# Schedule of the Pool engine's bias add relative to its normalised-input products in the fused two-layer tile pipeline

A Trainium2 kernel in raw Bass, reviewed for correctness before it was run.

## The reference

~~~python
import numpy as np
import jax
import jax.numpy as jnp
def _softmax(x, axis=-1):
    return jax.nn.softmax(x, axis=axis)
def _gelu(x):
    return jax.nn.gelu(x, approximate=True)
def _silu(x):
    return jax.nn.silu(x)
def _sigmoid(x):
    return jax.nn.sigmoid(x)
def _layernorm(x, axis=-1, eps=1e-05):
    m = jnp.mean(x, axis=axis, keepdims=True)
    v = jnp.var(x, axis=axis, keepdims=True)
    return (x - m) / jnp.sqrt(v + eps)
def _scatter_add(tgt, idx, src, axis=0):
    return tgt.at[idx].add(src)
def _segment_sum(src, seg, n):
    return jax.ops.segment_sum(src, seg, n)
kernel_name = 'mk_cond_seq_d2_seqx_r4_6b415d'
def setup_inputs(seed: int=0):
    np.random.seed(seed)
    _w = jnp.asarray
    def _rec_inputs():
        import jax
        import jax.numpy as jnp
        _rk = jax.random.key(seed)
        x = -0.0003929 + 0.9999 * jax.random.normal(jax.random.fold_in(_rk, 1), (32, 64, 256), jnp.float32)
        _lenS = 64 - jax.random.randint(jax.random.fold_in(_rk, 7), (32,), 0, max(1, 64 // 4) + 1, jnp.int32)
        _lenS2 = 64 - jax.random.randint(jax.random.fold_in(_rk, 8), (32,), 0, max(1, 64 // 4) + 1, jnp.int32)
        cond_256 = -0.0209273 + 1.04763 * jax.random.normal(jax.random.fold_in(_rk, 11), (32, 64), jnp.float32)
        return (x, cond_256)
    x, cond_256 = _rec_inputs()
    def _L0_cond_setup():
        import jax, jax.numpy as jnp
        import numpy as np
        EPS = 1e-06
        def act_quant(x):
            scale = 127.0 / jnp.clip(jnp.max(jnp.abs(x), axis=-1, keepdims=True), 1e-05, None)
            return jnp.clip(jnp.round(x * scale), -128.0, 127.0) / scale
        def weight_quant(w):
            scale = 1.0 / jnp.clip(jnp.mean(jnp.abs(w)), 1e-05, None)
            return jnp.clip(jnp.round(w * scale), -1.0, 1.0) / scale
        key = jax.random.key(seed)
        k0, k1, k2, k3, k4 = jax.random.split(key, 5)
        B, S, D, FF, C = (4, 1024, 256, 1024, 64)
        return {'x': jax.random.normal(k0, (B, S, D), jnp.float32), 'cond': jax.random.normal(k1, (B, C), jnp.float32), 'norm_w': jax.random.normal(k2, (D, C), jnp.float32) * 0.02, 'up_w': jax.random.normal(k3, (2 * FF, D), jnp.float32) * 0.02, 'down_w': jax.random.normal(k4, (D, FF), jnp.float32) * 0.02}
    _L0_cond_all = _L0_cond_setup()
    _L0_cond_in = {k: v for k, v in _L0_cond_all.items() if k in ('norm_w', 'up_w', 'down_w')}
    del _L0_cond_all
    def _L1_cond_setup():
        import jax, jax.numpy as jnp
        import numpy as np
        DIM = 256
        BN = 128
        H = 64
        DELTA_SCALE = 0.1
        key = jax.random.key(seed)
        ks = jax.random.split(key, 10)
        B, L = (16, 512)
        def init(k, shape, fan_in):
            bound = 1.0 / np.sqrt(fan_in)
            return jax.random.uniform(k, shape, jnp.float32, -bound, bound)
        return {'x': jax.random.normal(ks[0], (B, L, DIM), jnp.float32), 'h_lang': jax.random.normal(ks[1], (B, H), jnp.float32), 'Wd': init(ks[2], (BN, DIM), DIM), 'bd': init(ks[3], (BN,), DIM), 'Wu': init(ks[4], (DIM, BN), BN), 'bu': init(ks[5], (DIM,), BN), 'Wdd': init(ks[6], (BN * DIM, H), H), 'bdd': init(ks[7], (BN * DIM,), H), 'Wdu': init(ks[8], (DIM * BN, H), H), 'bdu': init(ks[9], (DIM * BN,), H)}
    _L1_cond_all = _L1_cond_setup()
    _L1_cond_in = {k: v for k, v in _L1_cond_all.items() if k in ('Wd', 'bd', 'Wu', 'bu', 'Wdd', 'bdd', 'Wdu', 'bdu')}
    del _L1_cond_all
    return {'x': x, 'cond_256': cond_256, 'L0_cond_norm_w': _L0_cond_in['norm_w'], 'L0_cond_up_w': _L0_cond_in['up_w'], 'L0_cond_down_w': _L0_cond_in['down_w'], 'L1_cond_Wd': _L1_cond_in['Wd'], 'L1_cond_bd': _L1_cond_in['bd'], 'L1_cond_Wu': _L1_cond_in['Wu'], 'L1_cond_bu': _L1_cond_in['bu'], 'L1_cond_Wdd': _L1_cond_in['Wdd'], 'L1_cond_bdd': _L1_cond_in['bdd'], 'L1_cond_Wdu': _L1_cond_in['Wdu'], 'L1_cond_bdu': _L1_cond_in['bdu']}
def reference(x, cond_256, L0_cond_norm_w, L0_cond_up_w, L0_cond_down_w, L1_cond_Wd, L1_cond_bd, L1_cond_Wu, L1_cond_bu, L1_cond_Wdd, L1_cond_bdd, L1_cond_Wdu, L1_cond_bdu):
    import jax
    import jax.numpy as jnp
    def _L0_cond_ref(x, cond, norm_w, up_w, down_w):
        import jax, jax.numpy as jnp
        import numpy as np
        EPS = 1e-06
        def act_quant(x):
            scale = 127.0 / jnp.clip(jnp.max(jnp.abs(x), axis=-1, keepdims=True), 1e-05, None)
            return jnp.clip(jnp.round(x * scale), -128.0, 127.0) / scale
        def weight_quant(w):
            scale = 1.0 / jnp.clip(jnp.mean(jnp.abs(w)), 1e-05, None)
            return jnp.clip(jnp.round(w * scale), -1.0, 1.0) / scale
        scale = cond @ norm_w.T + 1.0
        ms = jnp.mean(x * x, axis=-1, keepdims=True)
        h = x * (scale[:, None, :] * jax.lax.rsqrt(ms + EPS))
        u = h @ up_w.T
        val, gate = jnp.split(u, 2, axis=-1)
        h = val * jax.nn.gelu(gate, approximate=False)
        hq = h + jax.lax.stop_gradient(act_quant(h) - h)
        wq = down_w + jax.lax.stop_gradient(weight_quant(down_w) - down_w)
        y = hq @ wq.T
        return y + x
    def _L1_cond_ref(x, h_lang, Wd, bd, Wu, bu, Wdd, bdd, Wdu, bdu):
        import jax, jax.numpy as jnp
        import numpy as np
        DIM = 256
        BN = 128
        H = 64
        DELTA_SCALE = 0.1
        B, L, D = x.shape
        dWd = ((h_lang @ Wdd.T + bdd) * DELTA_SCALE).reshape(B, BN, D)
        dWu = ((h_lang @ Wdu.T + bdu) * DELTA_SCALE).reshape(B, D, BN)
        Wd_b = Wd + dWd
        Wu_b = Wu + dWu
        down = jax.nn.relu(jnp.einsum('bld,bnd->bln', x, Wd_b) + bd)
        up = jnp.einsum('bln,bdn->bld', down, Wu_b) + bu
        return x + up
    x = _L0_cond_ref(x, cond_256, L0_cond_norm_w, L0_cond_up_w, L0_cond_down_w)
    x = _L1_cond_ref(x, cond_256, L1_cond_Wd, L1_cond_bd, L1_cond_Wu, L1_cond_bu, L1_cond_Wdd, L1_cond_bdd, L1_cond_Wdu, L1_cond_bdu)
    return x
_drawn_inputs = setup_inputs
def setup_inputs(seed=0):
    import zlib
    import numpy as np
    out = dict(_drawn_inputs(seed))
    spreads = {}
    factors = {'L0_cond_norm_w': 8.0, 'L1_cond_bd': 3.17}
    for name, (base, spread) in spreads.items():
        noise = np.random.default_rng([zlib.crc32(name.encode()), seed]).standard_normal(out[name].shape)
        drawn = base * np.exp(spread * noise) if base else spread * noise
        out[name] = jnp.asarray(drawn.astype(out[name].dtype))
    for name, factor in factors.items():
        out[name] = (out[name] * factor).astype(out[name].dtype)
    return out
~~~

## The kernel before

This version deadlocked:

~~~text
DeadlockException: Deadlock detected!
simulate(): machine quiescent with 6 timeline(s) still parked — deadlock:
  core 0 I-1030: parked on SemWait { wait: SyncWait { sync_type: semaphore, id: 135, ant_name: Some("s_xr"), wait_mode: sem_ge_imm, wait_value: Some(3), wait_reg: None }, receive_overhead_ns: 12 }
  core 0 I-154: parked on SemWait { wait: SyncWait { sync_type: semaphore, id: 152, ant_name: Some("s_x1"), wait_mode: sem_ge_imm, wait_value: Some(1), wait_reg: None }, receive_overhead_ns: 35 }
  core 0 I-156: parked on DeviceAcquire { device: Engine { engine: Pool, component: WAIT_STAGE }, role: OTHER, parts: DeviceParts { mask: 65535, mode: 0 } }
  core 0 I-1610: parked on SemWait { wait: SyncWait { sync_type: semaphore, id: 156, ant_name: Some("s_tr_d"), wait_mode: sem_ge_reg, wait_value: None, wait_reg: Some("SP_tmp_76") }, receive_overhead_ns: 0 }
  core 0 I-291: parked on SemWait { wait: SyncWait { sync_type: semaphore, id: 137, ant_name: Some("s_hT32"), wait_mode: sem_ge_imm, wait_value: Some(3), wait_reg: None }, receive_overhead_ns: 4 }
  core 0 I-557: parked on SemWait { wait: SyncWait { sync_type: semaphore, id: 136, ant_name: Some("s_xT_ps"), wait_mode: sem_ge_imm, wait_value: Some(3), wait_reg: None }, receive_overhead_ns: 11 }
  Core 0: PL waits for DVE, DVE waits for PE, PE waits for PL.
  The program has branches, so an instruction said to be still to come may never run.
[cut]
~~~

~~~python
import concourse.bass as bass
from concourse import mybir
from contextlib import ExitStack
def build_program(nc, x, cond, norm_w, up_w, down_w, Wd, bd, Wu, bu, Wdd, bdd, Wdu, bdu, out):
    fp32, fp32r, bf16 = mybir.dt.float32, mybir.dt.float32r, mybir.dt.bfloat16
    ALU, ACT, AX = mybir.AluOpType, mybir.ActivationFunctionType, mybir.AxisListType
    P = 128
    B, L, D = x.shape
    H = cond.shape[1]
    F = down_w.shape[1]
    N = Wd.shape[0]
    T = B * L // P
    BT = P // L
    KD = D // P
    KF = F // P
    FC = 512
    CH = F // FC
    G = P // 32
    HH = H // 32
    ND = N // T
    NU = D // T
    EPS, DELTA_SCALE, QMAX = 1e-6, 0.1, 127.0
    ROUND = 1.5 * 2.0 ** 23
    assert (P, B, L, D, H, F, N) == (128, 32, 64, 256, 64, 1024, 128)
    x_rows = x.rearrange("(t a) l d -> (a l) t d", a=BT)
    out_rows = out.rearrange("(t a) l d -> (a l) t d", a=BT)
    wdd_v = Wdd.rearrange("(c q p r) h -> c p q (r h)", q=ND // G, p=P, r=D // 32)
    wdu_v = Wdu.rearrange("(c q p r) h -> c p q (r h)", q=NU // G, p=P, r=N // 32)
    ctx = ExitStack()
    with ctx:
        def sb(name, shape, dt=fp32):
            return ctx.enter_context(nc.sbuf_tensor(name, shape, dt))
        def pb(name, shape, dt=fp32):
            return ctx.enter_context(nc.psum_tensor(name, shape, dt))
        def sem(name):
            return ctx.enter_context(nc.semaphore(name))
        ident = sb("ident", [P, P])
        ident16 = sb("ident16", [P, P], bf16)
        ones = sb("ones", [P, P])
        x_sb = sb("x_sb", [P, T * D])
        x1b = x_sb
        x1T = sb("x1T", [P, T * KD * P])
        upT_hi = sb("upT_hi", [P, KD, 2 * F], fp32r)
        upT_lo = sb("upT_lo", [P, KD, 2 * F], fp32r)
        wqT = sb("wqT", [P, KF, D], bf16)
        WdT = sb("WdT", [P, KD, B, N])
        WuT = sb("WuT", [P, B, D])
        base_d = sb("base_d", [P, KD, N])
        base_u = sb("base_u", [P, D])
        nat_d = sb("nat_d", [P, 2, ND * D * H // P])
        nat_u = sb("nat_u", [P, 2, NU * N * H // P])
        tr_d = sb("tr_d", [P, HH, ND // G, D])
        tr_u = sb("tr_u", [P, HH, NU // G, N])
        cdiag = sb("cdiag", [P, HH, G, B])
        cond4 = sb("cond4", [P, H])
        cond4T = sb("cond4T", [P, HH, B])
        cT = sb("cT", [H, B])
        normT = sb("normT", [H, D])
        norm_sb = sb("norm_sb", [P, KD, H])
        scaleT = sb("scaleT", [P, KD, B])
        bd_sb = sb("bd_sb", [P, 1])
        bu_sb = sb("bu_sb", [P, D])
        sumsq = sb("sumsq", [P, T])
        var = sb("var", [P, T])
        root = sb("root", [P, T])
        rms = sb("rms", [P, T])
        newton = sb("newton", [P, T])
        wabs = sb("wabs", [P, 1])
        wmean = sb("wmean", [P, 1])
        wscale = sb("wscale", [P, 1])
        xr = [sb(f"xr{u}", [P, D]) for u in range(2)]
        hT32 = sb("hT32", [P, KD, P])
        hT_hi = [sb(f"hT_hi{u}", [P, KD, P], fp32r) for u in range(2)]
        hT_lo = [sb(f"hT_lo{u}", [P, KD, P], fp32r) for u in range(2)]
        gel = sb("gel", [P, CH, FC])
        hid = sb("hid", [P, F])
        hidr = sb("hidr", [P, F])
        q16 = [sb(f"q16_{u}", [P, F], bf16) for u in range(2)]
        qT = [sb(f"qT{u}", [P, KF, P], bf16) for u in range(2)]
        amax = sb("amax", [P, 1])
        step = [sb(f"step{u}", [P, 1]) for u in range(2)]
        istep = sb("istep", [P, 1])
        ystep = [sb(f"ystep{u}", [P, 1]) for u in range(2)]
        x1 = [sb(f"x1_{u}", [P, D]) for u in range(2)]
        dn = [sb(f"dn{u}", [P, P]) for u in range(2)]
        up_nat = WuT[:, :, :].rearrange("p b d -> p (b d)")[:, 0:2 * F * D // P].rearrange("p (k d) -> p k d", d=D)
        down_nat = WdT[:, 0, :, :].rearrange("p b n -> p (b n)")[:, 0:KD * F].rearrange("p (k f) -> p k f", f=F)
        down_cut = WdT[:, 1, :, :].rearrange("p b n -> p (b n)")[:, 0:KD * F].rearrange("p (k f) -> p k f", f=F)
        down16 = x1T[:, 0:KD * F // 2].bitcast(bf16).rearrange("p (k f) -> p k f", f=F)
        spare = WuT[:, :, :].rearrange("p b d -> p (b d)")[:, 2 * F * D // P:2 * F * D // P + 5 * D]
        junk = spare[:, 0:D]
        wd_nat = spare[:, D:2 * D]
        bdd_nat = spare[:, 2 * D:3 * D]
        wu_nat = spare[:, 3 * D:4 * D].rearrange("p (k n) -> p k n", n=N)
        bdu_nat = spare[:, 4 * D:5 * D].rearrange("p (k n) -> p k n", n=N)
        val_ps = [pb(f"val_ps{c}", [P, FC]) for c in range(CH)]
        gate_ps = [pb(f"gate_ps{c}", [P, FC]) for c in range(CH)]
        q_ps = pb("q_ps", [P, KF, P], bf16)
        y_ps = pb("y_ps", [P, 512])
        t_ps = pb("t_ps", [P, 512])
        gen_ps = pb("gen_ps", [P, 512])
        wq_ps2 = y_ps[:, :].bitcast(bf16).rearrange("p (k m) -> p k m", m=P)
        dn_ps = val_ps
        up_ps = gate_ps
        s_cond_in = sem("s_cond_in")
        s_bias_in = sem("s_bias_in")
        s_base_in = sem("s_base_in")
        s_x_in = sem("s_x_in")
        s_up_in = [sem(f"s_up_in{k}") for k in range(2)]
        s_down_in = sem("s_down_in")
        s_wdd_in = [sem(f"s_wdd_in{u}") for u in range(2)]
        s_wdu_in = [sem(f"s_wdu_in{u}") for u in range(2)]
        s_ident = sem("s_ident")
        s_pool = sem("s_pool")
        s_dve = sem("s_dve")
        s_cn_T = sem("s_cn_T")
        s_cn_sb = sem("s_cn_sb")
        s_scale_ps = sem("s_scale_ps")
        s_scale = sem("s_scale")
        s_sumsq = sem("s_sumsq")
        s_var = sem("s_var")
        s_root = sem("s_root")
        s_rms = sem("s_rms")
        s_upT_ps = sem("s_upT_ps")
        s_upT_hi = sem("s_upT_hi")
        s_upT_lo = sem("s_upT_lo")
        s_wabs = sem("s_wabs")
        s_wsum = sem("s_wsum")
        s_wscale = sem("s_wscale")
        s_down16 = sem("s_down16")
        s_wqT_ps = sem("s_wqT_ps")
        s_wqT = sem("s_wqT")
        s_base = sem("s_base")
        s_baseT_ps = sem("s_baseT_ps")
        s_baseT = sem("s_baseT")
        s_cdiag = sem("s_cdiag")
        s_xr = sem("s_xr")
        s_xT_ps = sem("s_xT_ps")
        s_hT32 = sem("s_hT32")
        s_hT_hi = sem("s_hT_hi")
        s_hT_lo = sem("s_hT_lo")
        s_u = sem("s_u")
        s_gel = sem("s_gel")
        s_hid = sem("s_hid")
        s_amax = sem("s_amax")
        s_step = sem("s_step")
        s_istep = sem("s_istep")
        s_ystep = sem("s_ystep")
        s_hidr = sem("s_hidr")
        s_q = sem("s_q")
        s_qT_ps = sem("s_qT_ps")
        s_qT = sem("s_qT")
        s_y = sem("s_y")
        s_x1 = sem("s_x1")
        s_x1b = sem("s_x1b")
        s_x1T_ps = sem("s_x1T_ps")
        s_x1T = sem("s_x1T")
        s_tr_d = sem("s_tr_d")
        s_tr_u = sem("s_tr_u")
        s_gd_ps = sem("s_gd_ps")
        s_gu_ps = sem("s_gu_ps")
        s_gd = sem("s_gd")
        s_gu = sem("s_gu")
        s_dn_ps = sem("s_dn_ps")
        s_dn = sem("s_dn")
        s_up_ps = sem("s_up_ps")
        s_fin = sem("s_fin")
        s_out = sem("s_out")
        UPG = 4
        UPN = 2 * F // P * KD // UPG
        block = ctx.enter_context(nc.Block())
        def over_tiles(engine, tile):
            for t in range(2):
                tile(t, t, t == 0, False)
            with engine.Fori(2, T - 2, 2) as i:
                for u in range(2):
                    tile(i + u, u, False, False)
            for t in range(T - 2, T):
                tile(t, t % 2, False, t == T - 1)
        @block.sync
        def _(sp):
            for g in range(G):
                sp.dma_start(cond4[32 * g:32 * g + 32, :], cond).then_inc(s_cond_in, 16)
            sp.dma_start(norm_sb[:, :, :], norm_w.rearrange("(k p) h -> p k h", p=P)).then_inc(s_cond_in, 16)
            sp.dma_start(x_sb[:, :].rearrange("p (t d) -> p t d", d=D), x_rows).then_inc(s_x_in, 16)
            up_v = up_w.rearrange("(k p) d -> p k d", p=P)
            half = F // P
            for k in range(2):
                sp.dma_start(up_nat[:, half * k:half * k + half, :],
                             up_v[:, half * k:half * k + half, :]).then_inc(s_up_in[k], 16)
            sp.dma_start(down_nat, down_w.rearrange("(k p) f -> p k f", p=P)).then_inc(s_down_in, 16)
            sp.dma_start(bd_sb[:, :], bd[:, None]).then_inc(s_bias_in, 16)
            sp.dma_start(bu_sb[:, :], bu[None, :].to_broadcast((P, D))).then_inc(s_bias_in, 16)
            sp.dma_start(wd_nat, Wd).then_inc(s_base_in, 16)
            sp.dma_start(bdd_nat, bdd.rearrange("(n d) -> n d", d=D)).then_inc(s_base_in, 16)
            sp.dma_start(wu_nat, Wu.rearrange("(k p) n -> p k n", p=P)).then_inc(s_base_in, 16)
            sp.dma_start(bdu_nat, bdu.rearrange("(k p n) -> p k n", p=P, n=N)).then_inc(s_base_in, 16)
            def chunk(t, u, first, last):
                if not (isinstance(t, int) and t < 2):
                    sp.wait_ge(s_tr_d, t - 1)
                sp.dma_start(nat_d[:, u, :].rearrange("p (q m) -> p q m", q=ND // G),
                             wdd_v[t]).then_inc(s_wdd_in[u], 16)
                if not (isinstance(t, int) and t < 2):
                    sp.wait_ge(s_tr_u, t - 1)
                sp.dma_start(nat_u[:, u, :].rearrange("p (q m) -> p q m", q=NU // G),
                             wdu_v[t]).then_inc(s_wdu_in[u], 16)
            over_tiles(sp, chunk)
            for t in range(T):
                sp.wait_ge(s_fin, t + 1)
                sp.dma_start(out_rows[:, t, :], x1b[:, t * D:t * D + D]).then_inc(s_out, 16)
            sp.wait_ge(s_out, 16 * T)
        @block.gpsimd
        def _(pool):
            nc.gpsimd.memset(ones[:, :], 1.0).then_inc(s_pool, 1)
            nc.gpsimd.memset(cdiag[:, :, :, :], 0.0).then_inc(s_cdiag, 1)
            pool.wait_ge(s_pool, 1)
            nc.gpsimd.affine_select(out=ident[:, :], in_=ones[:, :], compare_op=ALU.is_equal, fill=0.0,
                                    base=0, pattern=[[-1, P]], channel_multiplier=1).then_inc(s_ident, 1)
            pool.wait_ge(s_ident, 1)
            nc.gpsimd.tensor_copy(ident16[:, :], ident[:, :]).then_inc(s_ident, 1)
            def tile(t, u, first, last):
                pool.wait_ge(s_rms, 1)
                if not (isinstance(t, int) and t < 2):
                    pool.wait_ge(s_xT_ps, t - 1)
                nc.gpsimd.tensor_tensor(xr[u][:, :], x_sb[:, bass.ds(t * D, D)],
                                        rms[:, bass.ds(t, 1)].to_broadcast((P, D)), ALU.mult).then_inc(s_xr, 1)
                if not first:
                    add_bu(t - 1, 1 - u)
            def add_bu(t, u):
                pool.wait_ge(s_bias_in, 16 * 2)
                pool.wait_ge(s_x1, t + 1)
                nc.gpsimd.tensor_tensor(x1b[:, bass.ds(t * D, D)], x1[u][:, :], bu_sb[:, :],
                                        ALU.add).then_inc(s_x1b, 1)
            pool.wait_ge(s_x_in, 16)
            over_tiles(pool, tile)
            add_bu(T - 1, 1)
        @block.scalar
        def _(act):
            act.wait_ge(s_x_in, 16)
            for t in range(T):
                if t:
                    act.wait_ge(s_sumsq, t)
                nc.scalar.activation(junk, x_sb[:, t * D:t * D + D], ACT.Square,
                                     accum_out=sumsq[:, t:t + 1]).then_inc(s_sumsq, 1)
            act.wait_ge(s_var, 1)
            nc.scalar.activation(root[:, :], var[:, :], ACT.Sqrt).then_inc(s_root, 1)
            for k in range(UPN):
                act.wait_ge(s_upT_ps, k + 1)
                kd, blk = k % KD, k // KD * UPG
                nc.scalar.activation(upT_hi[:, kd, blk * P:(blk + UPG) * P], val_ps[k % 2][:, :],
                                     ACT.Copy).then_inc(s_upT_hi, 1)
            def hT_high(t, u):
                act.wait_ge(s_hT32, t + 1)
                if not (isinstance(t, int) and t < 2):
                    act.wait_ge(s_u, CH * (t - 1))
                nc.scalar.activation(hT_hi[u][:, :, :], hT32[:, :, :], ACT.Copy).then_inc(s_hT_hi, 1)
            def gelu(t, c, first):
                act.wait_ge(s_u, CH * t + c + 1)
                if not first:
                    act.wait_ge(s_hid, CH * (t - 1) + c + 1)
                nc.scalar.activation(gel[:, c, :], gate_ps[c][:, :], ACT.Gelu).then_inc(s_gel, 1)
            def copy_qT(t, u):
                act.wait_ge(s_qT_ps, t + 1)
                if not (isinstance(t, int) and t < 2):
                    act.wait_ge(s_y, t - 1)
                nc.scalar.activation(qT[u][:, :, :], q_ps[:, :, :], ACT.Copy).then_inc(s_qT, 1)
            def copy_x1T(t):
                act.wait_ge(s_x1T_ps, t + 1)
                nc.scalar.activation(x1T[:, bass.ds(t * KD * P, KD * P)], t_ps[:, 0:KD * P],
                                     ACT.Copy).then_inc(s_x1T, 1)
            hT_high(0, 0)
            for k in range(KD):
                act.wait_ge(s_wqT_ps, k + 1)
                nc.scalar.activation(wqT[:, :, k * P:(k + 1) * P], (q_ps if k == 0 else wq_ps2)[:, :, :],
                                     ACT.Copy).then_inc(s_wqT, 1)
            def tile(t, u, first, last):
                gelu(t, 0, first)
                if not first:
                    copy_qT(t - 1, 1 - u)
                if not last:
                    hT_high(t + 1, 1 - u)
                gelu(t, 1, first)
                act.wait_ge(s_istep, t + 1)
                if not first:
                    act.wait_ge(s_q, t)
                nc.scalar.activation(hidr[:, :], hid[:, :], ACT.Copy, scale=istep[:, :],
                                     bias=ROUND).then_inc(s_hidr, 1)
                if not first:
                    copy_x1T(t - 1)
            over_tiles(act, tile)
            copy_qT(T - 1, 1)
            copy_x1T(T - 1)
            act.wait_ge(s_bias_in, 16 * 2)
            def relu(t, u, first, last):
                act.wait_ge(s_dn_ps, t + 1)
                if not (isinstance(t, int) and t < 2):
                    act.wait_ge(s_up_ps, t - 1)
                nc.scalar.activation(dn[u][:, :], dn_ps[u][:, 0:P], ACT.Relu, bias=bd_sb[:, :]).then_inc(s_dn, 1)
            over_tiles(act, relu)
        @block.vector
        def _(dve):
            chain = [0]
            def link(ins):
                chain[0] += 1
                ins.then_inc(s_dve, 1)
                dve.wait_ge(s_dve, chain[0])
            dve.wait_ge(s_cond_in, 16 * 5)
            link(nc.vector.transpose(cond4T[:, :, :], cond4[:, :].rearrange("p (k h) -> p k h", h=32)))
            dve.wait_ge(s_cdiag, 1)
            for g in range(G):
                q = slice(32 * g, 32 * g + 32)
                nc.vector.tensor_scalar(cdiag[q, :, g, :], cond4T[q, :, :], DELTA_SCALE, None,
                                        ALU.mult).then_inc(s_cdiag, 1)
            dve.wait_ge(s_cn_T, 1)
            nc.vector.tensor_copy(cT[:, :], y_ps[0:H, 0:B])
            nc.vector.tensor_copy(normT[:, :], y_ps[0:H, P:P + D]).then_inc(s_cn_sb, 1)
            dve.wait_ge(s_scale_ps, 1)
            nc.vector.tensor_scalar(scaleT[:, :, :], t_ps[:, 0:KD * B].rearrange("p (k b) -> p k b", b=B), 1.0,
                                    None, ALU.add).then_inc(s_scale, 1)
            dve.wait_ge(s_sumsq, T)
            nc.vector.tensor_scalar(var[:, :], sumsq[:, :], 1.0 / D, EPS, ALU.mult, ALU.add).then_inc(s_var, 1)
            dve.wait_ge(s_var, 1)
            dve.wait_ge(s_root, 1)
            link(nc.vector.reciprocal(rms[:, :], root[:, :]))
            link(nc.vector.tensor_tensor(newton[:, :], rms[:, :], rms[:, :], ALU.mult))
            link(nc.vector.tensor_tensor(newton[:, :], newton[:, :], var[:, :], ALU.mult))
            link(nc.vector.tensor_scalar(newton[:, :], newton[:, :], -0.5, 1.5, ALU.mult, ALU.add))
            nc.vector.tensor_tensor(rms[:, :], rms[:, :], newton[:, :], ALU.mult).then_inc(s_rms, 1)
            def hT_scale(t):
                dve.wait_ge(s_xT_ps, t + 1)
                if not (isinstance(t, int) and t < 1):
                    dve.wait_ge(s_hT_lo, t)
                    dve.wait_ge(s_hT_hi, t)
                nc.vector.tensor_tensor(
                    hT32[:, :, :].rearrange("p k (a l) -> p k a l", a=BT),
                    t_ps[:, 0:KD * P].rearrange("p (k a l) -> p k a l", k=KD, a=BT),
                    scaleT[:, :, bass.ds(t * BT, BT)].unsqueeze(3).to_broadcast((P, KD, BT, L)),
                    ALU.mult).then_inc(s_hT32, 1)
            def hT_low(t, u):
                dve.wait_ge(s_hT_hi, t + 1)
                if not (isinstance(t, int) and t < 2):
                    dve.wait_ge(s_u, CH * (t - 1))
                nc.vector.tensor_tensor(hT_lo[u][:, :, :], hT32[:, :, :], hT_hi[u][:, :, :].bitcast(fp32),
                                        ALU.subtract).then_inc(s_hT_lo, 1)
            def transpose_d(t, u, first):
                dve.wait_ge(s_wdd_in[u], 16 * slot_count(t, u))
                if not first:
                    dve.wait_ge(s_gd_ps, t)
                for k in range(HH):
                    src = nat_d[:, u, :].rearrange("p (q r k h) -> p k q r h", k=HH, h=32, q=ND // G)
                    dst = tr_d[:, k, :, :].rearrange("p q (l r) -> p q r l", l=32)
                    for_q = nc.vector.transpose(dst, src[:, k])
                for_q.then_inc(s_tr_d, 1)
            def transpose_u(t, u, first):
                dve.wait_ge(s_wdu_in[u], 16 * slot_count(t, u))
                if not first:
                    dve.wait_ge(s_gu_ps, t)
                for k in range(HH):
                    src = nat_u[:, u, :].rearrange("p (q r k h) -> p k q r h", k=HH, h=32, q=NU // G)
                    dst = tr_u[:, k, :, :].rearrange("p q (l r) -> p q r l", l=32)
                    last = nc.vector.transpose(dst, src[:, k])
                last.then_inc(s_tr_u, 1)
            def slot_count(t, u):
                return t // 2 + 1 if isinstance(t, int) else HALF[0] + 1
            def weights_d(t):
                dve.wait_ge(s_gd_ps, t + 1)
                nc.vector.tensor_tensor(
                    WdT[:, :, :, bass.ds(t * ND, ND)].rearrange("p k b n -> p k n b"),
                    gen_ps[:, :].rearrange("p (k n b) -> p k n b", k=KD, b=B),
                    base_d[:, :, bass.ds(t * ND, ND)].unsqueeze(3).to_broadcast((P, KD, ND, B)),
                    ALU.add).then_inc(s_gd, 1)
            def weights_u(t):
                dve.wait_ge(s_gu_ps, t + 1)
                nc.vector.tensor_tensor(
                    WuT[:, :, bass.ds(t * NU, NU)].rearrange("p b d -> p d b"),
                    gen_ps[:, :].rearrange("p (d b) -> p d b", b=B),
                    base_u[:, bass.ds(t * NU, NU)].unsqueeze(2).to_broadcast((P, NU, B)),
                    ALU.add).then_inc(s_gu, 1)
            def hidden(t, c, first):
                dve.wait_ge(s_gel, CH * t + c + 1)
                if not first and c == 0:
                    dve.wait_ge(s_hidr, t)
                nc.vector.tensor_tensor(hid[:, c * FC:c * FC + FC], val_ps[c][:, :], gel[:, c, :],
                                        ALU.mult).then_inc(s_hid, 1)
            def residual(t, u):
                dve.wait_ge(s_y, t + 1)
                dve.wait_ge(s_ystep, t + 1)
                if not (isinstance(t, int) and t < 2):
                    dve.wait_ge(s_x1T_ps, t - 1)
                    dve.wait_ge(s_x1b, t - 1)
                nc.vector.scalar_tensor_tensor(x1[u][:, :], y_ps[:, 0:D], ystep[u][:, :],
                                               x_sb[:, bass.ds(t * D, D)], ALU.mult, ALU.add).then_inc(s_x1, 1)
            for k in range(UPN):
                kd, blk = k % KD, k // KD * UPG
                dve.wait_ge(s_upT_hi, k + 1)
                nc.vector.tensor_tensor(upT_lo[:, kd, blk * P:(blk + UPG) * P], val_ps[k % 2][:, :],
                                        upT_hi[:, kd, blk * P:(blk + UPG) * P].bitcast(fp32),
                                        ALU.subtract).then_inc(s_upT_lo, 1)
            hT_scale(0)
            hT_low(0, 0)
            transpose_d(0, 0, True)
            transpose_u(0, 0, True)
            dve.wait_ge(s_down_in, 16)
            nc.vector.tensor_reduce(wabs[:, :], down_nat, AX.XY, ALU.add,
                                    apply_absolute_value=True).then_inc(s_wabs, 1)
            dve.wait_ge(s_wsum, 1)
            link(nc.vector.tensor_scalar(wmean[:, :], y_ps[:, 0:1], 1.0 / (D * F), 1e-5, ALU.mult, ALU.max))
            link(nc.vector.reciprocal(wscale[:, :], wmean[:, :]))
            link(nc.vector.tensor_scalar(down_cut, down_nat, wscale[:, :], 1.0, ALU.mult, ALU.min))
            link(nc.vector.tensor_scalar(down_cut, down_cut, -1.0, ROUND, ALU.max, ALU.add))
            nc.vector.tensor_scalar(down16, down_cut, -ROUND, None, ALU.add).then_inc(s_down16, 1)
            dve.wait_ge(s_base_in, 64)
            nc.vector.scalar_tensor_tensor(wd_nat, bdd_nat, DELTA_SCALE, wd_nat, ALU.mult, ALU.add)
            nc.vector.scalar_tensor_tensor(wu_nat, bdu_nat, DELTA_SCALE, wu_nat, ALU.mult, ALU.add).then_inc(s_base, 1)
            dve.wait_ge(s_baseT_ps, 1)
            nc.vector.tensor_copy(base_d[:, :, :].rearrange("p k n -> p (k n)"), gen_ps[:, 0:KD * N])
            nc.vector.tensor_copy(base_u[:, :], gen_ps[:, KD * N:KD * N + D]).then_inc(s_baseT, 1)
            dve.wait_ge(s_baseT, 1)
            HALF = [None]
            def tile(t, u, first, last):
                hidden(t, 0, first)
                if not last:
                    hT_scale(t + 1)
                weights_d(t)
                if not last:
                    hT_low(t + 1, 1 - u)
                    transpose_d(t + 1, 1 - u, False)
                hidden(t, 1, first)
                if not first:
                    residual(t - 1, 1 - u)
                dve.wait_ge(s_hid, CH * (t + 1))
                nc.vector.tensor_reduce(amax[:, :], hid[:, :], AX.X, ALU.max,
                                        apply_absolute_value=True).then_inc(s_amax, 1)
                dve.wait_ge(s_amax, t + 1)
                nc.vector.tensor_scalar(step[u][:, :], amax[:, :], 1e-5, 1.0 / QMAX, ALU.max,
                                        ALU.mult).then_inc(s_step, 1)
                dve.wait_ge(s_step, t + 1)
                nc.vector.reciprocal(istep[:, :], step[u][:, :]).then_inc(s_istep, 1)
                nc.vector.tensor_tensor(ystep[u][:, :], step[u][:, :], wmean[:, :], ALU.mult).then_inc(s_ystep, 1)
                weights_u(t)
                dve.wait_ge(s_hidr, t + 1)
                if not (isinstance(t, int) and t < 2):
                    dve.wait_ge(s_qT_ps, t - 1)
                nc.vector.tensor_scalar(q16[u][:, :], hidr[:, :], -ROUND, QMAX, ALU.add,
                                        ALU.min).then_inc(s_q, 1)
                if not last:
                    transpose_u(t + 1, 1 - u, False)
            for t in range(2):
                tile(t, t, t == 0, False)
            with dve.Fori(2, T - 2, 2) as i:
                for u in range(2):
                    HALF[0] = (i + u + 1) // 2
                    tile(i + u, u, False, False)
            for t in range(T - 2, T):
                tile(t, t % 2, False, t == T - 1)
            residual(T - 1, 1)
            def finish(t, u, first, last):
                dve.wait_ge(s_up_ps, t + 1)
                dve.wait_ge(s_x1b, t + 1)
                nc.vector.tensor_tensor(x1b[:, bass.ds(t * D, D)], up_ps[u][:, 0:D], x1b[:, bass.ds(t * D, D)],
                                        ALU.add).then_inc(s_fin, 1)
            over_tiles(dve, finish)
        @block.tensor
        def _(pe):
            pe.wait_ge(s_ident, 2)
            pe.wait_ge(s_cond_in, 16 * 5)
            nc.tensor.transpose(y_ps[0:H, 0:B], cond4[0:B, :], ident[0:B, 0:B])
            for k in range(KD):
                last = nc.tensor.transpose(y_ps[0:H, P + k * P:2 * P + k * P], norm_sb[:, k, :], ident[:, :])
            last.then_inc(s_cn_T, 1)
            pe.wait_ge(s_cn_sb, 1)
            for k in range(KD):
                last = nc.tensor.matmul(t_ps[:, k * B:k * B + B], normT[:, k * P:k * P + P], cT[:, :],
                                        start=True, stop=True)
            last.then_inc(s_scale_ps, 1)
            for k in range(UPN):
                kd, blk = k % KD, k // KD * UPG
                pe.wait_ge(s_up_in[blk // (F // P)], 16)
                if k >= 2:
                    pe.wait_ge(s_upT_lo, k - 1)
                for j in range(UPG):
                    last = nc.tensor.transpose(val_ps[k % 2][:, j * P:j * P + P],
                                               up_nat[:, blk + j, kd * P:kd * P + P], ident[:, :])
                last.then_inc(s_upT_ps, 1)
            def transpose_x(t, u):
                pe.wait_ge(s_xr, t + 1)
                if isinstance(t, int) and t == 0:
                    pe.wait_ge(s_scale, 1)
                elif not (isinstance(t, int) and t < 3):
                    pe.wait_ge(s_x1T, t - 2)
                    pe.wait_ge(s_hT32, t)
                else:
                    pe.wait_ge(s_hT32, t)
                for k in range(KD):
                    last = nc.tensor.transpose(t_ps[:, k * P:k * P + P], xr[u][:, k * P:k * P + P], ident[:, :])
                last.then_inc(s_xT_ps, 1)
            def up(t, u, c, first):
                if first and c == 0:
                    pe.wait_ge(s_upT_lo, UPN)
                if not first:
                    pe.wait_ge(s_hid, CH * (t - 1) + c + 1)
                if c == 0:
                    pe.wait_ge(s_hT_lo, t + 1)
                for ps, col in ((gate_ps[c], F + c * FC), (val_ps[c], c * FC)):
                    terms = [(a, w, k) for k in range(KD)
                             for a, w in ((hT_hi, upT_hi), (hT_hi, upT_lo), (hT_lo, upT_hi))]
                    for n, (a, w, k) in enumerate(terms):
                        last = nc.tensor.matmul(ps[:, :], a[u][:, k, :], w[:, k, col:col + FC],
                                                start=n == 0, stop=n == len(terms) - 1)
                last.then_inc(s_u, 1)
            def transpose_q(t, u):
                pe.wait_ge(s_q, t + 1)
                if isinstance(t, int) and t == 0:
                    pe.wait_ge(s_wqT, KD)
                else:
                    pe.wait_ge(s_qT, t)
                for k in range(KF):
                    last = nc.tensor.transpose(q_ps[:, k, :], q16[u][:, k * P:k * P + P], ident16[:, :])
                last.then_inc(s_qT_ps, 1)
            def down(t, u):
                pe.wait_ge(s_qT, t + 1)
                if not (isinstance(t, int) and t < 1):
                    pe.wait_ge(s_x1, t)
                for k in range(KF):
                    last = nc.tensor.matmul(y_ps[:, 0:D], qT[u][:, k, :], wqT[:, k, :],
                                            start=k == 0, stop=k == KF - 1)
                last.then_inc(s_y, 1)
            def generate_d(t, first):
                pe.wait_ge(s_tr_d, t + 1)
                if first:
                    pe.wait_ge(s_baseT, 1)
                else:
                    pe.wait_ge(s_gu, t)
                for kd in range(KD):
                    for q in range(ND // G):
                        at = (kd * (ND // G) + q) * P
                        for k in range(HH):
                            last = nc.tensor.matmul(gen_ps[:, at:at + P], tr_d[:, k, q, kd * P:kd * P + P],
                                                    cdiag[:, k, :, :].rearrange("p g b -> p (g b)"),
                                                    start=k == 0, stop=k == HH - 1)
                last.then_inc(s_gd_ps, 1)
            def generate_u(t):
                pe.wait_ge(s_tr_u, t + 1)
                pe.wait_ge(s_gd, t + 1)
                for q in range(NU // G):
                    for k in range(HH):
                        last = nc.tensor.matmul(gen_ps[:, q * P:q * P + P], tr_u[:, k, q, :],
                                                cdiag[:, k, :, :].rearrange("p g b -> p (g b)"),
                                                start=k == 0, stop=k == HH - 1)
                last.then_inc(s_gu_ps, 1)
            def transpose_x1(t, u, after_x):
                pe.wait_ge(s_x1, t + 1)
                pe.wait_ge(s_hT32, after_x)
                if not (isinstance(t, int) and t < 1):
                    pe.wait_ge(s_x1T, t)
                for k in range(KD):
                    last = nc.tensor.transpose(t_ps[:, k * P:k * P + P], x1[u][:, k * P:k * P + P], ident[:, :])
                last.then_inc(s_x1T_ps, 1)
            transpose_x(0, 0)
            pe.wait_ge(s_wabs, 1)
            nc.tensor.matmul(y_ps[:, 0:1], ones[:, :], wabs[:, :], start=True, stop=True).then_inc(s_wsum, 1)
            pe.wait_ge(s_down16, 1)
            for k in range(KD):
                for f in range(KF):
                    last = nc.tensor.transpose((q_ps if k == 0 else wq_ps2)[:, f, :],
                                               down16[:, k, f * P:f * P + P], ident16[:, :])
                last.then_inc(s_wqT_ps, 1)
            pe.wait_ge(s_base, 1)
            for k in range(KD):
                nc.tensor.transpose(gen_ps[:, k * N:k * N + N], wd_nat[:, k * P:k * P + P], ident[:, :])
            for k in range(KD):
                last = nc.tensor.transpose(gen_ps[:, KD * N + k * P:KD * N + k * P + P], wu_nat[:, k, :], ident[:, :])
            last.then_inc(s_baseT_ps, 1)
            pe.wait_ge(s_cdiag, 1 + G)
            def tile(t, u, first, last):
                up(t, u, 0, first)
                if not first:
                    transpose_q(t - 1, 1 - u)
                if not last:
                    transpose_x(t + 1, 1 - u)
                generate_d(t, first)
                up(t, u, 1, first)
                if not first:
                    down(t - 1, 1 - u)
                generate_u(t)
                if not first:
                    transpose_x1(t - 1, 1 - u, T if last else t + 2)
            over_tiles(pe, tile)
            transpose_q(T - 1, 1)
            down(T - 1, 1)
            transpose_x1(T - 1, 1, T)
            pe.wait_ge(s_gd, T)
            pe.wait_ge(s_gu, T)
            pe.wait_ge(s_hid, CH * T)
            for t in range(T + 1):
                if t < T:
                    pe.wait_ge(s_x1T, t + 1)
                    if t >= 2:
                        pe.wait_ge(s_dn, t - 1)
                    for a in range(BT):
                        for k in range(KD):
                            last = nc.tensor.matmul(
                                dn_ps[t % 2][:, a * L:a * L + L], WdT[:, k, t * BT + a, :],
                                x1T[:, (t * KD + k) * P + a * L:(t * KD + k) * P + a * L + L],
                                start=k == 0, stop=k == KD - 1)
                    last.then_inc(s_dn_ps, 1)
                if t >= 1:
                    v = t - 1
                    pe.wait_ge(s_dn, v + 1)
                    if v >= 2:
                        pe.wait_ge(s_fin, v - 1)
                    for a in range(BT):
                        last = nc.tensor.matmul(up_ps[v % 2][a * L:a * L + L, 0:D], dn[v % 2][:, a * L:a * L + L],
                                                WuT[:, v * BT + a, :], start=True, stop=True)
                    last.then_inc(s_up_ps, 1)
_INS = ["x", "cond_256", "L0_cond_norm_w", "L0_cond_up_w", "L0_cond_down_w", "L1_cond_Wd", "L1_cond_bd",
        "L1_cond_Wu", "L1_cond_bu", "L1_cond_Wdd", "L1_cond_bdd", "L1_cond_Wdu", "L1_cond_bdu"]
def kernel(**inputs):
    import numpy as _np
    import concourse.bacc as _bacc
    from concourse import mybir as _mybir
    from concourse.bass_utils import run_bass_kernel_spmd as _run
    nc = _bacc.Bacc("TRN2", target_bir_lowering=False, num_devices=1)
    arrays, args = {}, []
    for name in _INS:
        a = _np.ascontiguousarray(inputs[name])
        arrays[f"in_{name}"] = a
        args.append(nc.dram_tensor(f"in_{name}", a.shape, _mybir.dt.from_np(a.dtype), kind="ExternalInput").ap())
    shape = inputs["x"].shape
    args.append(nc.dram_tensor("out_0", shape, _mybir.dt.float32, kind="ExternalOutput").ap())
    build_program(nc, *args)
    r = _run(nc, [arrays], core_ids=[0])
    return r.results[0]["out_0"]
~~~

## The change

The Pool engine produces the normalised rows `xr` for each tile and also adds the up-projection bias `bu` to each finished first-layer tile, writing into `x1b`, which shares storage with `x_sb`. The previous version stopped with Pool, PE and DVE waiting on each other. The bias add now trails the `xr` product by two tiles, so Pool issues `xr` for tile t before it waits for `x1` of tile t-2. The last two bias adds are drained after the loop.

~~~diff
--- before.py
+++ after.py
@@ -223,17 +223,18 @@
                 if not (isinstance(t, int) and t < 2):
                     pool.wait_ge(s_xT_ps, t - 1)
                 nc.gpsimd.tensor_tensor(xr[u][:, :], x_sb[:, bass.ds(t * D, D)],
                                         rms[:, bass.ds(t, 1)].to_broadcast((P, D)), ALU.mult).then_inc(s_xr, 1)
-                if not first:
-                    add_bu(t - 1, 1 - u)
+                if not (isinstance(t, int) and t < 2):
+                    add_bu(t - 2, u)
             def add_bu(t, u):
                 pool.wait_ge(s_bias_in, 16 * 2)
                 pool.wait_ge(s_x1, t + 1)
                 nc.gpsimd.tensor_tensor(x1b[:, bass.ds(t * D, D)], x1[u][:, :], bu_sb[:, :],
                                         ALU.add).then_inc(s_x1b, 1)
             pool.wait_ge(s_x_in, 16)
             over_tiles(pool, tile)
+            add_bu(T - 2, 0)
             add_bu(T - 1, 1)
         @block.scalar
         def _(act):
             act.wait_ge(s_x_in, 16)
~~~

## The check

The check is the build for the chip, then a run in the instruction-level simulator with its race detector on. The run must end, and the outputs must be finite and agree with the reference within bounds. The ways it can end:

A. it passes
B. a data race: two accesses to the same memory (SBUF, PSUM or DRAM) that nothing orders, a PSUM bank conflict among them
C. a semaphore race: a wait that different increments can meet, or an increment or clear that is not ordered with a wait and can change what the wait sees
D. deadlock or hang: instructions wait on each other for ever, whether the build finds the cycle, the simulator stops, or the run times out
E. NaN or inf turns up in an output or on the way
F. wrong values: finite, but they differ from the reference by more than the check allows
G. a read of memory that was never written or still holds another tile's data, or an access out of bounds
H. the build refuses the kernel: no space, an operand or instruction that the hardware rules do not allow, or a check of the builder such as low-precision accumulation
I. the chip stops the program with an error

## The review, before the run

T is 16. Every engine runs tiles 0 and 1 as Python integers, tiles 2 to 13 in `Fori`, and tiles 14 and 15 as integers.

**The old cycle.** Pool sat in `add_bu(0)` ahead of `xr(2)`. `residual(0)` follows `hT_scale(2)` on DVE, which needs `transpose_x(2)`, which needs `xr(2)`. Pool tile t now issues `xr(t)` and then `add_bu(t - 2, u)`. That add waits for `s_x1 >= t-1`, posted by `residual(t-2)` in DVE tile t-1. The only Pool product needed before it is `xr(t)`, which is already issued.

**Other cycles, steady tile t.**
- PE `transpose_x(t+1)` needs `s_xr >= t+2`. Pool reaches `xr(t+1)` after `add_bu(t-2)`, which finished on tile t-1's residual. It also needs `s_x1T >= t-1`, posted in ACT tile t-1.
- `down(t-1)` needs `s_qT >= t`. ACT gets there after `gelu(t,0)` and `transpose_q(t-1)`; `up(t,0)`, which feeds the gelu, and `transpose_q(t-1)` are both earlier on PE.
- `generate_u(t)` needs `s_gd >= t+1`. `weights_d(t)` depends only on earlier PE work.
- `residual(t-1)` needs `s_x1b >= t-2`, which is `add_bu(t-3)` in Pool tile t-1. It also needs `s_x1T_ps >= t-2`, which is past.
- SP `chunk(t)` needs `s_tr_d` and `s_tr_u >= t-1`, always two tiles behind.

No cycle remains.

**Drain.** Tile 15 issues `add_bu(13, 1)`, and then `add_bu(T - 2, 0)` and `add_bu(T - 1, 1)` follow. That gives 16 increments of `s_x1b` for `finish`, which waits up to 16. `residual(15)` needs only 14. Parity holds because t-2 and t share u.

**The longer life of `x1[u]`.** `residual(t)` overwrites tile t-2. It waits on `dve.wait_ge(s_x1T_ps, t - 1)` and `dve.wait_ge(s_x1b, t - 1)`, which cover both readers.

**The `x1b`/`x_sb` alias.** Readers of x tile t are ACT Square, Pool `xr(t)` and DVE `residual(t)`. All are behind `s_x1 >= t+1` before `add_bu(t)` writes. `finish` waits for `s_x1b`, and the output DMA waits for `s_fin`.

**Loop addresses.** `(t - 2) * D` starts at zero for i=2, u=0, and the first register wait there is 1. Neither is negative.

**PSUM.** Eight banks are used.
- `t_ps`: `transpose_x` waits for `s_x1T` and `s_hT32`, and `transpose_x1` waits for `s_hT32 >= t+2` and `s_x1T`.
- `gen_ps` alternates through `s_gd` and `s_gu`; `y_ps` is guarded by `s_x1`, and `q_ps` by `s_qT`.
- `val_ps` and `gate_ps` are guarded by `s_hid`. Their reuse as `dn_ps` and `up_ps` waits for `s_hid >= 32`, then for `s_dn` and `s_fin`.
- Accumulation groups in one bank run one after another, so a later start clears no open group.

**SBUF reuse.**
- `hid` waits for `s_hidr`, `hidr` for `s_q`, and `q16` for `s_qT_ps`.
- `hT_hi` and `hT_lo` wait for `s_u`.
- `down16` inside `x1T`, and `up_nat`, `wd_nat` and `wu_nat` inside `WuT`, are read by PE before the `s_x1T_ps` and `s_gu_ps` increments that release their overwriters.

**DMA counts.** In the loop `HALF[0] + 1` gives i/2+1 for slot 1 and i/2+2 for slot 0, which are the true arrival counts. Shared DMA semaphores are waited for in full (80, 32, 64, 256).

**Values.** Wdd and Wdu block indexing gives n = 4q+g, d = 8l+r and d = 4q+g, n = 4l+r, matching the block-diagonal `cdiag`. PE transposes `x1` without `bu`; `bu` enters only the final sum. Quantised sums stay below 2^24. A rounding flip moves an output by roughly 1e-4.

**Least trust.** The `Fori` bodies of the compute engines and the second layer were never executed in the stopped run, so a latent value error or race there would show only now.

A 87%, B 4%, C 1%, D 3%, E 1%, F 3%, G 0.5%, H 0.3%, I 0.2%.

Forecast: A

## The result

The version passed the check.

## Why

The earlier run and this one differ only in the Pool engine's add calls, so the pair decides the main point: Pool's order caused the stop.

**The old stop, placed in code order.**
- On Pool, tile 1 held `add_bu(0)` after `xr(1)` and before `xr(2)`.
- On PE, tile 1 holds `transpose_x(2)`, whose wait is `pe.wait_ge(s_xr, t + 1)`, that is 3.
- On DVE, tile 1 holds `hT_scale(2)`, which waits for `s_xT_ps` of 3. `residual(0)`, the first to post `s_x1`, stands later in the same tile.

The tool shows exactly these waits: `s_x1` at 1, `s_xr` at 3 and `s_xT_ps` at 3. Pool waited for DVE, DVE for PE, and PE for the `xr(2)` behind Pool's own wait. ACT at `s_hT32` 3 and SP at `s_tr_d` were stuck behind them.

**Why the new order has no cycle there.** Pool now issues `xr(t)` and then `add_bu(t - 2, u)`. The add needs `residual(t-2)`, which runs in DVE tile t-1 after `hT_scale(t)`. That step needs `xr(t)`, already issued. Taking tile 3: `xr(3)` follows `add_bu(0)`, which needs `residual(0)` in DVE tile 1. `hT_scale(3)`, the first DVE step to need `xr(3)`, is in DVE tile 2.

**Reuse of `x1[u]`.** The add now reads it later, so `residual(t)` must not overwrite tile t-2 early. `dve.wait_ge(s_x1T_ps, t - 1)` and `dve.wait_ge(s_x1b, t - 1)` cover both readers. For `residual(2)` the second wait is 1, posted by `add_bu(0)` in Pool tile 2. For tiles 2 to 14 a second path also orders the two, since an `hT_scale` step that precedes `residual(t)` on DVE needs an `xr` that Pool issues after that add. For `residual(15)` no `xr` follows `add_bu(13)`, so without the wait the longer lag would leave the DVE write unordered against the Pool read (not run).

**Reuse of `xr[u]`.** `pool.wait_ge(s_xT_ps, t - 1)` holds `xr(t)` until `transpose_x(t-2)` has read the buffer.

**The alias of `x1b` and `x_sb`.** `pool.wait_ge(s_x1, t + 1)` puts the write of tile t after `residual(t)`, the last reader of the original x rows. `finish` then waits with `dve.wait_ge(s_x1b, t + 1)`.

**Counts.** The tiles make 14 adds, for tiles 0 to 13, and `add_bu(T - 2, 0)` and `add_bu(T - 1, 1)` make 16. `finish` asks for up to 16.

**Small slips that would have broken it (none run).**
- Leaving out `add_bu(T - 2, 0)` gives 15 increments, and `finish` of tile 15 waits for ever.
- Keeping the guard `if not first` makes tile 1 call `add_bu(-1, 1)`. Its wait value is 0, and it asks for an unwritten `x1[1]` and for columns before the tensor.
- Passing `1 - u` would read the other tile's buffer, since tile t-2 has the parity of tile t.

**Weight staging.** Two loads on one `s_wdd_in[u]` are never in flight together. `sp.wait_ge(s_tr_d, t - 1)` holds chunk t until tile t-2 is transposed, and that transpose waited for its own load.

**What the evidence does not settle.** One pass shows that the run ended, the race detector found nothing and the values agreed. It does not show that each wait is needed, how much numerical margin remains, or whether a different lag would also hold.

## On a chip

The Trainium skill's page "ScalarE: Activation LUTs" says activation functions are evaluated from piecewise cubic tables, built to an error budget per function, so Gelu and Sqrt on a chip may differ from the exact values. How a chip rounds the `fp32r` high and low parts rests on nothing shown. Speed was not shown either.

## The review in hindsight

The forecast was right. The deciding step was placing the add against the DVE tile that feeds it: "The only Pool product needed before it is `xr(t)`, which is already issued." The word only is too strong there, since `residual(t-2)` also waits for `add_bu(t-4)`, but Pool issues that two tiles earlier. With the drain count of 16 and the `x1[u]` guard, this closed three of the ways in which the changed lines could fail.

There are other small flaws. The SBUF section never names the reuse guard of `xr[u]`, `pool.wait_ge(s_xT_ps, t - 1)`, although it stands in the changed function. The line "`weights_d(t)` depends only on earlier PE work" is too short. On DVE, `weights_d(t)` also stands behind `hidden(t, 0)`, which needs ACT's `gelu(t, 0)`, and behind `hT_scale(t+1)`, which needs Pool's `xr(t+1)`. Both are satisfied by steps that come earlier, so the conclusion stands.

The remark that the compute engines' `Fori` bodies had not run in the stopped version was accurate: Pool, PE, DVE and ACT were all held in tile 1. It was a fair place to put the remaining doubt.

## What to carry to other kernels

When one in-order engine both feeds a pipeline and consumes its late result, write down for each trip which feed the awaited result depends on, and check that this feed stands before the wait on that engine. When a consumer is moved later by some trips, recheck three things: the guard on the buffer it reads, the slot parity, and the number of drain calls against the final wait value. Also check the first trip at which the moved call may run, so that no index goes below zero.
